# A change to a kernel

A Trainium2 kernel in raw Bass. Each change is traced through the code before it is run; then its result is given, and at the end why.

## The inputs

From the reference program:

~~~python
kernel_name = 'mk_xattn_seq_d1_seqx_r2_432b35'
~~~

The reference program's inputs, by name, type and shape:

~~~text
x: float32 [16, 256, 512]
ctx_1024: float32 [16, 256, 512]
fside_BxSx2_0: float32 [16, 256, 2]
fside_BxS2x2_0: float32 [16, 256, 2]
mask_BxS2_bf1: bool [16, 256]
L0_xattn_q_norm_g: float32 [512]
L0_xattn_q_norm_b: float32 [512]
L0_xattn_kv_norm_g: float32 [512]
L0_xattn_kv_norm_b: float32 [512]
L0_xattn_in_proj_w: float32 [1536, 512]
L0_xattn_in_proj_b: float32 [1536]
L0_xattn_out_proj_w: float32 [512, 512]
L0_xattn_out_proj_b: float32 [512]
L0_xattn_spatial_scale: float32 [16]
L0_xattn_spatial_offset: float32 [16]
L0_xattn_mlp_norm_g: float32 [512]
L0_xattn_mlp_norm_b: float32 [512]
L0_xattn_mlp_w1: float32 [2048, 512]
L0_xattn_mlp_b1: float32 [2048]
L0_xattn_mlp_w2: float32 [512, 2048]
L0_xattn_mlp_b2: float32 [512]
~~~

## The kernel

This version passes the check below. Parts that the changes do not touch are left out, as marked.

~~~python
from contextlib import ExitStack
import concourse.bass as bass
from concourse import mybir
F32 = mybir.dt.float32
F32R = mybir.dt.float32r
BF16 = mybir.dt.bfloat16
F16 = mybir.dt.float16
U8 = mybir.dt.uint8
ALU = mybir.AluOpType
ACT = mybir.ActivationFunctionType
P = 128
LN_EPS = 1e-05
P_SCALE = 2.0 ** 14
HI, LO = 0, 1
PASSES = ((HI, HI), (HI, LO), (LO, HI))
PV_PASSES = ((0, 0), (0, 1), (0, 2), (1, 0), (1, 1))
class Signal:
    def __init__(self, sem, step=1):
        self.sem, self.step, self.count = sem, step, 0
class Queue:
    def __init__(self):
        self.ops, self.seen = [], {}
    def wait(self, *marks):
        for mark in marks:
            if mark is None:
                continue
            signal, value = mark
            if self.seen.get(id(signal), 0) < value:
                self.seen[id(signal)] = value
                self.ops.append(lambda e, s=signal.sem, v=value: e.wait_ge(s, v))
    def do(self, make, signal=None):
        if signal is None:
            self.ops.append(make)
            return None
        signal.count += signal.step
        self.ops.append(lambda e, s=signal: make(e).then_inc(s.sem, s.step))
        return signal, signal.count
    def run(self, engine):
        for op in self.ops:
            op(engine)
def build_block(nc, x, ctx, tok_xy, q_xy, mask, w_qkv, w_o, w_1, w_2, cols, b_o, b_2, sp_scale, sp_offset, out, x1_dram):
    B, L, D = x.shape
    T = ctx.shape[1]
    H = sp_scale.shape[1]
    HD = D // H
    FF = w_1.shape[1]
    KT = D // P
    LC, TC = L // P, T // P
    HG, HPG = H // 4, 4
    MT = FF // P
    N_ITEMS = B * H
    GROUP_TOK = 512
    N_GROUPS = B * L // GROUP_TOK
    GT = GROUP_TOK // P
    SCORE_SCALE = float(HD) ** -0.5
    assert (L, T, D, HD, KT, HG) == (256, 256, 512, 32, 4, 4)
    es = ExitStack()
    with es:
        ARENA, ARENA_END = 16512, 229344
        at, top = {}, [ARENA]
        def sb(name, shape, dt, off=None):
            size = mybir.dt.size(dt)
            for n in shape[1:]:
                size *= n
            if off is None:
                off = top[0]
                top[0] += (size + 31) // 32 * 32
                assert top[0] <= ARENA_END, (name, top[0])
            at[name] = off
            return nc.alloc_sbuf_tensor_at(name, shape, dt, offset=off)
        ident = sb("ident", [P, P], F32)
        cols_sb = sb("cols", [P, cols.shape[1]], F32)
        scale_neg = sb("scale_neg", [P, H], F32)
        offset_sb = sb("offset", [P, H], F32)
        q_neg = sb("q_neg", [P, B * LC * 2], F32)
        gq = sb("gq", [P, KT], F32)
        bias_qkv = sb("bias_qkv", [P, 12], F32)
# ... lines 78 to 82 left out
        b_o_sb = sb("b_o", [P, D], F32)
        SOFT_RING, PT_RING, STACK_RING = 7, 6, 3
# ... lines 85 to 88 left out
        w_qkv_sb = sb("w_qkv_sb", [P, 2, KT, 3 * D], F32R)
        xT = sb("xT", [P, 2, 2, 2, KT, L], F32R)
        raw = sb("raw", [P, 4, D], F32)
        tok_rows = sb("tok_rows", [P, 2, T], F32)
        sq = sb("sq", [P, LC, T], F32)
        stack = sb("stack", [P, STACK_RING, HPG, 2, L], F32R)
        qk_parts = sb("qk_parts", [P, 3, 2, L], F32R)
        v_rest = sb("v_rest", [P, D], F32)
        soft = sb("soft", [P, SOFT_RING, LC, T], F32)
        pT = sb("pT", [P, PT_RING, 2, TC * L], F16)
        v_parts = sb("v_parts", [P, 2, TC, 3, D], BF16)
        dist = sb("dist", [P, 2, LC, T], F32)
        attnT = sb("attnT", [P, 2, 2, HG, L], F32R)
        w_o_sb = sb("w_o_sb", [P, 2, KT, D], F32R)
        mask_u8 = sb("mask_u8", [P, T], U8)
        mask_row = sb("mask_row", [P, 2, T], F32)
        CHUNKS, CHUNK = MT // 4, 4
        chunk_bytes = 2 * KT * CHUNK * P * 4
        w_1_sb = [sb(f"w_1_{c}", [P, 2, KT, CHUNK * P], F32R, at["w_qkv_sb"] + c * chunk_bytes) for c in range(CHUNKS)]
        w_2_at = (at["stack"] + chunk_bytes // 2, at["soft"], at["soft"] + chunk_bytes, at["w_o_sb"])
# ... lines 109 to 113 left out
        x1_g = [sb(f"x1_g{g}", [P, GT, D], F32, off) for g, off in enumerate((at["raw"], at["soft"] + 2 * chunk_bytes))]
# ... lines 115 to 122 left out
        def bank(name):
            return es.enter_context(nc.psum_tensor(name, [P, 512], F32))
        ps_s = [bank("ps_s0"), bank("ps_s1")]
        ps_pt = [bank("ps_pt0"), bank("ps_pt1")]
        ps_pv = bank("ps_pv")
        ps_tr = bank("ps_tr")
        ps_qk = bank("ps_qk")
        ps_vo = bank("ps_vo")
        def sig(name, step=1):
            return Signal(es.enter_context(nc.semaphore(name)), step)
        def dsig(name):
            return sig(name, 16)
        pe, act, dve, pool, sp = Queue(), Queue(), Queue(), Queue(), Queue()
        s_cols, s_small, s_bo = dsig("s_cols"), dsig("s_small"), dsig("s_bo")
        cols_in = sp.do(lambda e: e.dma_start(cols_sb[:], cols), s_cols)
        small_in = None
        for dst, src in ((scale_neg[:], sp_scale.to_broadcast([P, H])), (offset_sb[:], sp_offset.to_broadcast([P, H])),
                         (q_neg[:], q_xy)):
            small_in = sp.do(lambda e, d=dst, s=src: e.dma_start(d, s), s_small)
        bo_in = sp.do(lambda e: e.dma_start(b_o_sb[:], b_o.to_broadcast([P, D])), s_bo)
        G_Q, B_Q, G_KV, B_KV, B_IN, G_M, B_M, B_1 = 0, 4, 8, 12, 16, 28, 32, 36
        s_id, s_cst = sig("s_id"), sig("s_cst")
        pool.wait(pool.do(lambda e: e.memset(ident[:], 0.0), s_id))
        ident_done = pool.do(lambda e: e.affine_select(out=ident[:], in_=ident[:], compare_op=ALU.not_equal, fill=1.0,
                                                       base=0, pattern=[[-1, P]], channel_multiplier=1), s_id)
        pool.wait(ident_done)
        ones_done = pool.do(lambda e: e.memset(stack[96:97, :, :, 0, :].bitcast(F32), 1.0), s_id)
        pool.wait(ones_done)
        half_done = pool.do(lambda e: e.memset(neg_half[:], -0.5), s_id)
        dve.wait(cols_in, small_in)
        dve.do(lambda e: e.tensor_scalar(scale_neg[:], scale_neg[:], -1.0, None, ALU.mult), s_cst)
        gq_done = dve.do(lambda e: e.tensor_scalar(gq[:], cols_sb[:, G_Q:G_Q + KT], SCORE_SCALE, None, ALU.mult), s_cst)
        consts_done = dve.do(lambda e: e.tensor_scalar(q_neg[:], q_neg[:], -1.0, None, ALU.mult), s_cst)
        s_w = [dsig("s_w0"), dsig("s_w1")]
        s_w_hi, s_w_lo, s_bmm, s_bcol = sig("s_w_hi"), sig("s_w_lo"), sig("s_bmm"), sig("s_bcol")
        stages = (raw[:], soft[:, 0:4, :, :].rearrange("p a b c -> p a (b c)"))
        w_lo_done = {}
        bmm_done = None
        def weight_parts(sec, k):
            if sec < 3:
                return [w_qkv_sb[:, part, k, sec * D:(sec + 1) * D] for part in (HI, LO)]
            return [w_o_sb[:, part, k, :] for part in (HI, LO)]
        for sec in range(4):
            stage = stages[sec % 2]
            src = w_o if sec == 3 else w_qkv[:, sec * D:(sec + 1) * D]
            sp.wait(w_lo_done.get(sec - 2), bmm_done if sec >= 2 else None)
            w_in = sp.do(lambda e, d=stage, s=src.rearrange("(k p) n -> p k n", p=P): e.dma_start(d, s), s_w[sec % 2])
            if sec < 3:
                b_ln = B_Q if sec == 0 else B_KV
                pe.wait(w_in, cols_in)
                for m in range(KT):
                    for k in range(KT):
                        mm = lambda e, m=m, k=k, sec=sec, st=stage, b=b_ln: e.matmul(
                            ps_tr[:, sec * KT + m:sec * KT + m + 1], st[:, k, m * P:(m + 1) * P],
                            cols_sb[:, b + k:b + k + 1], start=(k == 0), stop=(k == KT - 1))
                        last = pe.do(mm, s_bmm if (m, k) == (KT - 1, KT - 1) else None)
                bmm_done = last
            act.wait(w_in, gq_done)
            dve.wait(w_in)
            for k in range(KT):
                hi, lo = weight_parts(sec, k)
                g = {0: gq[:, k:k + 1], 3: 1.0}.get(sec, cols_sb[:, G_KV + k:G_KV + k + 1])
                hi_done = act.do(lambda e, o=hi, i=stage[:, k, :], g=g: e.activation(o, i, ACT.Copy, scale=g), s_w_hi)
                dve.wait(hi_done, gq_done)
                w_lo_done[sec] = dve.do(lambda e, o=lo, i=stage[:, k, :], g=g, h=hi: e.scalar_tensor_tensor(
                    out=o, in0=i, scalar=g, in1=h.bitcast(F32), op0=ALU.mult, op1=ALU.subtract), s_w_lo)
        stage_free = (w_lo_done[3], w_lo_done[2], bmm_done)
        dve.wait(bmm_done)
        dve.wait(dve.do(lambda e: e.tensor_tensor(bias_qkv[:], ps_tr[:, 0:12], cols_sb[:, B_IN:B_IN + 12], ALU.add), s_bcol))
        bcol_done = dve.do(lambda e: e.tensor_scalar(bias_qkv[:, 0:KT], bias_qkv[:, 0:KT], SCORE_SCALE, None, ALU.mult), s_bcol)
        s_raw = [dsig(f"s_raw{i}") for i in range(4)]
        s_st, s_ag, s_ve, s_rs, s_ap = sig("s_st"), sig("s_ag"), sig("s_ve"), sig("s_rs"), sig("s_ap")
        s_xtr, s_xhi, s_xlo = sig("s_xtr"), sig("s_xhi"), sig("s_xlo")
        s_qk, s_qkhi, s_qklo = sig("s_qk"), sig("s_qkhi"), sig("s_qklo")
        s_stack = [dsig(f"s_stack{i}") for i in range(4)]
        s_v, s_va, s_vr, s_vb, s_vc = [sig(n) for n in ("s_v", "s_va", "s_vr", "s_vb", "s_vc")]
# ... lines 199 to 204 left out
        done = {}
        FIRST_USE = ("xlo_last", "qklo_last", "vo_free", "vc_last", "x1st_last", "gy_last")
        def got(*key):
            if key not in done and (key[0] in FIRST_USE or any(i < 0 for i in key[1:])):
                return None
            return done[key]
        CTX, X = 1, 0
        x_rows = x.rearrange("b (c p) d -> (b c) p d", p=P)
        c_rows = ctx.rearrange("b (c p) d -> (b c) p d", p=P)
        def load_tile(b, i):
            src = (x_rows if i < 2 else c_rows)[b * 2 + i % 2]
            sp.wait(got("xtr", b - 1, i), *(stage_free if b == 0 else ()))
            done["raw", b, i] = sp.do(lambda e: e.dma_start(raw[:, i, :], src), s_raw[i])
        def load_geometry(b):
            sp.wait(got("sq", b - 1))
            done["xy", b] = sp.do(lambda e, b=b: e.dma_start(
                tok_rows[:], tok_xy[b:b + 1].to_broadcast([P, 2, T])), s_xy)
            sp.wait(got("mrow_conv", b - 1))
            done["mask", b] = sp.do(lambda e, b=b: e.dma_start(mask_u8[96:97, :], mask[b:b + 1, :]), s_mu)
        def norm_stats(b, i):
            dve.wait(got("raw", b, i), got("ap", b - 1, i), got("rstd", b - 1, i // 2))
            st = dve.do(lambda e: e.bn_stats(stats[:, i, :], raw[:, i, :]), s_st)
            dve.wait(st)
            done["ag", b, i] = dve.do(lambda e: e.bn_aggr(mean_var[:, i, :], stats[:, i, :]), s_ag)
        def norm_eps(b, which):
            pair = slice(2 * which, 2 * which + 2)
            dve.wait(got("ag", b, 2 * which + 1), got("rstd", b - 1, which))
            done["ve", b, which] = dve.do(lambda e: e.tensor_scalar(
                var_eps[:, pair], mean_var[:, pair, 1], LN_EPS, None, ALU.add), s_ve)
        def norm_rstd(b, which):
            pair = slice(2 * which, 2 * which + 2)
            pool.wait(got("ve", b, which), half_done, got("ap", b - 1, 2 * which + 1))
            done["rstd", b, which] = pool.do(lambda e: e.tensor_tensor(rstd[:, pair], var_eps[:, pair], neg_half[:, pair], ALU.pow), s_rs)
        def norm_apply(b, i):
            dve.wait(got("rstd", b, i // 2))
            done["ap", b, i] = dve.do(lambda e: e.tensor_scalar(
                raw[:, i, :], raw[:, i, :], mean_var[:, i, 0:1], rstd[:, i:i + 1], ALU.subtract, ALU.mult), s_ap)
        def x_transpose(b, i):
            pe.wait(got("ap", b, i), got("xlo_last"), ident_done, bcol_done)
            for k in range(KT):
                tr = lambda e, i=i, k=k: e.transpose(ps_tr[:, k * P:(k + 1) * P], raw[:, i, k * P:(k + 1) * P], ident[:])
                last = pe.do(tr, s_xtr if k == KT - 1 else None)
            done["xtr", b, i] = last
# ... lines 248 to 255 left out
            done["xlo", b, i] = done["xlo_last",] = dve.do(lambda e, o=lo, s=src, h=hi: e.tensor_tensor(
                o, s, h.bitcast(F32), ALU.subtract), s_xlo)
        def qk_steps(G, which):
            b, hg = divmod(G, HG)
            ring = b % 2
            steps = []
            for k in range(KT):
                for wp, xp in PASSES:
                    first, last = (k, wp, xp) == (0, 0, 0), (k, wp, xp) == (KT - 1,) + PASSES[-1]
                    col = which * D + hg * P
                    mm = lambda e, k=k, wp=wp, xp=xp, f=first, l=last, c=col: e.matmul(
                        ps_qk[:, which * L:(which + 1) * L], w_qkv_sb[:, wp, k, c:c + P], xT[:, ring, which, xp, k, :], start=f, stop=l)
                    def step(mm=mm, f=first, l=last):
                        if f:
                            pe.wait(got("xlo", b, 2 * which + 1), got("qklo_last"), w_lo_done[1])
                        r = pe.do(mm, s_qk if l else None)
                        if l:
                            done["qk", G, which] = r
                    steps.append(step)
            return steps
        def qk_split(G):
# ... lines 277 to 280 left out
                his = slice(0, 2) if which else slice(1, 3)
                hi_of.append(qk_parts[:, his, which, :])
                lo_of.append(qk_parts[:, 2 if which else 0, which, :])
            act.wait(got("qk", G, 1), got("stack", G - 1), bcol_done)
            for which in range(2):
                twice = src[which].rearrange("p (o l) -> p o l", o=1).to_broadcast([P, 2, L])
                hi_done = act.do(lambda e, o=hi_of[which], i=twice, c=col[which]: e.activation(o, i, ACT.Identity, bias=c), s_qkhi)
            dve.wait(hi_done)
            for which in range(2):
                done["qklo", G] = done["qklo_last",] = dve.do(
# ... lines 291 to 302 left out
        def mask_steps(b):
            row, src = mask_row[96:97, b % 2, :], mask_u8[96:97, :]
            dve.wait(got("mask", b), got("stack", 4 * (b - 1) - 1))
            m1 = dve.do(lambda e: e.tensor_scalar(row, src, 0.0, -3.0e38, ALU.is_equal, ALU.mult), s_mrow)
            done["mrow_conv", b] = m1
            dve.wait(m1)
            done["mrow", b] = dve.do(lambda e: e.tensor_scalar(row, row, 3.0e38, None, ALU.mult), s_mrow)
        def v_steps(b, tt):
            ring = b % 2
            steps = []
            for k in range(KT):
                for xp, wp in PASSES:
                    first, last = (k, xp, wp) == (0, 0, 0), (k, xp, wp) == (KT - 1,) + PASSES[-1]
                    mm = lambda e, k=k, wp=wp, xp=xp, f=first, l=last: e.matmul(
                        ps_vo[:], xT[:, ring, 1, xp, k, tt * P:(tt + 1) * P], w_qkv_sb[:, wp, k, 2 * D:3 * D], start=f, stop=l)
                    def step(mm=mm, f=first, l=last):
                        if f:
                            pe.wait(got("xlo", b, 3), got("vo_free"), w_lo_done[2])
                        r = pe.do(mm, s_v if l else None)
                        if l:
                            done["vproj", b, tt] = r
                    steps.append(step)
            return steps
        def v_split(b, tt):
            first = v_parts[:, b % 2, tt, 0, :]
            act.wait(got("vproj", b, tt), got("pv", 4 * (b - 2) + 3))
            va = act.do(lambda e: e.activation(first, ps_vo[:], ACT.Copy), s_va)
            dve.wait(va, got("vc_last"))
            done["vr", b, tt] = done["vo_free",] = dve.do(lambda e: e.tensor_tensor(v_rest[:], ps_vo[:], first, ALU.subtract), s_vr)
        def v_second(b, tt):
            act.wait(got("vr", b, tt))
            done["vb", b, tt] = act.do(lambda e: e.activation(v_parts[:, b % 2, tt, 1, :], v_rest[:], ACT.Copy), s_vb)
        def v_third(b, tt):
            pool.wait(got("vb", b, tt))
            done["v", b, tt] = done["vc_last",] = pool.do(lambda e: e.tensor_tensor(
                v_parts[:, b % 2, tt, 2, :], v_rest[:], v_parts[:, b % 2, tt, 1, :], ALU.subtract), s_vc)
        def dist_square(b, c):
            act.wait(got("xy", b), consts_done, got("d2", b - 1), got("bias", H * (b - 1) - 1))
            for lc in range(LC):
                dst = (dist[:, b % 2, lc, :], sq[:, lc, :])[c]
                col = (b * LC + lc) * 2 + c
                done["sq", b] = act.do(lambda e, o=dst, q=col: e.activation(o, tok_rows[:, c, :], ACT.Square, bias=q_neg[:, q:q + 1]), s_sq)
        def dist_sum(b):
            dve.wait(got("sq", b))
            d = dist[:, b % 2, :, :]
            done["d2", b] = dve.do(lambda e: e.tensor_tensor(d, d, sq[:], ALU.add), s_d2)
        def dist_floor(b):
            dve.wait(got("d2", b))
            d = dist[:, b % 2, :, :]
            done["d2max", b] = dve.do(lambda e: e.tensor_scalar(d, d, 0.0, None, ALU.max), s_d2)
        def dist_sqrt(b):
            d = dist[:, b % 2, :, :]
            act.wait(got("d2max", b))
            done["dist", b] = act.do(lambda e: e.activation(d, d, ACT.Sqrt), s_dist)
        def bias_tile(i):
            b, h = divmod(i, H)
            pool.wait(got("dist", b), got("t", i - SOFT_RING), consts_done, *(stage_free if i < SOFT_RING else ()))
            done["bias", i] = pool.do(lambda e: e.tensor_scalar(
                soft[:, i % SOFT_RING, :, :], dist[:, b % 2, :, :], scale_neg[:, h:h + 1], offset_sb[:, h:h + 1], ALU.mult, ALU.add), s_bias)
        def scores(i):
            b, h = divmod(i, H)
            ring, j = (i // 4) % STACK_RING, i % 4
            pe.wait(got("stack", i // 4), got("max", i - 2))
            for lc in range(LC):
                mm = lambda e, lc=lc: e.matmul(ps_s[i % 2][:, lc * T:(lc + 1) * T], stack[0:97, ring, j, 0, lc * P:(lc + 1) * P],
                                               stack[0:97, ring, j, 1, :], start=True, stop=True)
                r = pe.do(mm, s_score if lc == LC - 1 else None)
            done["score", i] = r
        def score_max(i):
            dve.wait(got("score", i), got("bias", i), got("exp", i - SOFT_RING))
            for lc in range(LC):
                done["max", i] = done["max", i, lc] = dve.do(lambda e, lc=lc: e.tensor_tensor_reduce(
                    soft[:, i % SOFT_RING, lc, :], ps_s[i % 2][:, lc * T:(lc + 1) * T], soft[:, i % SOFT_RING, lc, :], -1.0, 3.0e38,
                    ALU.add, ALU.min, neg_max[:, i % SOFT_RING, lc:lc + 1]), s_max)
# ... lines 377 to 383 left out
        def inverse(i):
            dve.wait(got("exp", i), got("norm", i - SOFT_RING))
            done["inv", i] = dve.do(lambda e: e.reciprocal(row_inv[:, i % SOFT_RING, :], row_sum[:, i % SOFT_RING, :]), s_inv)
        def normalise(i):
            pool.wait(got("inv", i))
            for lc in range(LC):
                done["norm", i] = pool.do(lambda e, lc=lc: e.tensor_scalar(
                    soft[:, i % SOFT_RING, lc, :], soft[:, i % SOFT_RING, lc, :], row_inv[:, i % SOFT_RING, lc:lc + 1], P_SCALE, ALU.mult, ALU.mult), s_norm)
# ... lines 392 to 399 left out
        def p_parts(i):
            hi, lo = pT[:, i % PT_RING, 0, :], pT[:, i % PT_RING, 1, :]
            act.wait(got("t", i), got("pv", (i - PT_RING) // 4) if i >= PT_RING else None)
            hi_done = act.do(lambda e: e.activation(hi, ps_pt[i % 2][:], ACT.Copy), s_pthi)
            dve.wait(hi_done)
            done["ptlo", i] = dve.do(lambda e: e.tensor_tensor(lo, ps_pt[i % 2][:], hi, ALU.subtract), s_ptlo)
        ROUNDS = [(tc, pp, vp) for tc in range(TC) for pp, vp in PV_PASSES]
# ... lines 407 to 416 left out
            done["pv", G] = r
        def attn_scale(G):
            hg = G % HG
            dve.wait(got("pv", G), got("alo", G - 1), bcol_done)
            done["y", G] = dve.do(lambda e: e.tensor_scalar(
                attn_y[:], ps_pv[:, 0:L], 1.0 / P_SCALE, bias_qkv[:, 2 * KT + hg:2 * KT + hg + 1], ALU.mult, ALU.add), s_y)
        def attn_hi(G):
            b, hg = divmod(G, HG)
            act.wait(got("y", G), got("oproj", b - 2, 1))
            done["ahi", G] = act.do(lambda e: e.activation(attnT[:, b % 2, HI, hg, :], attn_y[:], ACT.Copy), s_ahi)
        def attn_lo(G):
            b, hg = divmod(G, HG)
            pool.wait(got("ahi", G))
            done["alo", G] = pool.do(lambda e: e.tensor_tensor(
                attnT[:, b % 2, LO, hg, :], attn_y[:], attnT[:, b % 2, HI, hg, :].bitcast(F32), ALU.subtract), s_alo)
        def o_steps(b, tt):
            steps = []
            for k in range(KT):
                for ap_, wp in PASSES:
                    first, last = (k, ap_, wp) == (0, 0, 0), (k, ap_, wp) == (KT - 1,) + PASSES[-1]
                    mm = lambda e, k=k, wp=wp, ap_=ap_, f=first, l=last: e.matmul(
                        ps_vo[:], attnT[:, b % 2, ap_, k, tt * P:(tt + 1) * P], w_o_sb[:, wp, k, :], start=f, stop=l)
                    def step(mm=mm, f=first, l=last):
                        if f:
                            pe.wait(got("alo", 4 * b + 3), got("vo_free"), w_lo_done[3])
                        r = pe.do(mm, s_o if l else None)
                        if l:
                            done["oproj", b, tt] = r
                    steps.append(step)
            return steps
        def load_residual(b, tt):
            sp.wait(got("x1st_last"))
            done["res", b, tt] = sp.do(lambda e: e.dma_start(x1_t[:], x_rows[b * 2 + tt]), s_res)
        def add_residual(b, tt):
            dve.wait(got("oproj", b, tt), got("res", b, tt))
            r = done["vo_free",] = dve.do(lambda e: e.tensor_tensor(x1_t[:], ps_vo[:], x1_t[:], ALU.add), s_x1)
            sp.wait(r)
            done["x1st", b, tt] = done["x1st_last",] = sp.do(lambda e: e.dma_start(x1_dram[b * 2 + tt], x1_t[:]), s_x1st)
        s_w1, s_w2 = [dsig(f"s_w1_{c}") for c in range(CHUNKS)], [dsig(f"s_w2_{c}") for c in range(CHUNKS)]
# ... lines 456 to 464 left out
        LAST_G, LAST_B, LAST_I = B * HG - 1, B - 1, B * H - 1
        def w1_load(c):
            sp.wait(got("qk", LAST_G, 1), got("vproj", LAST_B, 1))
            done["w1in", c] = sp.do(lambda e: e.dma_start(
                w_1_raw[c][:],
                w_1[:, c * CHUNK * P:(c + 1) * CHUNK * P].rearrange("(k p) n -> p k n", p=P)), s_w1[c])
        def w1_hi(c, k):
            act.wait(got("w1in", c))
            done["w1hi", c, k] = act.do(lambda e: e.activation(
                w_1_sb[c][:, HI, k, :], w_1_raw[c][:, k, :], ACT.Copy), s_w1hi)
        def w1_lo(c, k):
            dve.wait(got("w1hi", c, k))
            done["w1lo", c] = dve.do(lambda e: e.tensor_tensor(
                w_1_sb[c][:, LO, k, :], w_1_raw[c][:, k, :], w_1_sb[c][:, HI, k, :].bitcast(F32), ALU.subtract), s_w1lo)
        def w2_load(c):
            sp.wait(got(*(("score", LAST_I - HPG), ("pv", LAST_G), ("pv", LAST_G), ("oproj", LAST_B, 1))[c]))
            done["w2in", c] = sp.do(lambda e: e.dma_start(
                w_2_raw[c][:],
                w_2[c * CHUNK * P:(c + 1) * CHUNK * P, :].rearrange("(m p) n -> p m n", p=P)), s_w2[c])
# ... lines 484 to 491 left out
        def b2_load():
            sp.wait(got("bias", LAST_I))
            done["b2in",] = sp.do(lambda e: e.dma_start(b_2_sb[:], b_2.to_broadcast([P, D])), s_b2)
        def g_load(g):
            for i in range(GT):
                sp.wait(*[got("x1st", 2 * g + 1, tt) for tt in range(2)], got("gst", g - 2, i),
                        *(got("xtr", LAST_B, n) for n in range(4)) if g == 0 else (got("pv", LAST_G), got("bias", LAST_I)))
                done["gin", g, i] = sp.do(lambda e, i=i: e.dma_start(x1_g[g % 2][:, i, :], x1_dram[g * GT + i]), s_g[g % 2 * 4 + i])
        def g_bias(g, i):
            pool.wait(got("gin", g, i), bo_in)
            tile = x1_g[g % 2][:, i, :]
            done["gbo", g, i] = pool.do(lambda e: e.tensor_tensor(tile, tile, b_o_sb[:], ALU.add), s_gbo)
        def g_stats(g, i):
            dve.wait(got("gbo", g, i), *(got("gap", g - 1, n) for n in range(GT)), *(got("ap", LAST_B, n) for n in range(4)))
            st = dve.do(lambda e: e.bn_stats(stats[:, i, :], x1_g[g % 2][:, i, :]), s_gst)
            dve.wait(st)
            done["gag", g] = dve.do(lambda e: e.bn_aggr(mean_var[:, i, :], stats[:, i, :]), s_gag)
        def g_eps(g):
            dve.wait(got("gag", g), got("rstd", LAST_B, CTX), got("rstd", LAST_B, X))
            done["gve", g] = dve.do(lambda e: e.tensor_scalar(var_eps[:], mean_var[:, :, 1], LN_EPS, None, ALU.add), s_gve)
        def g_rstd(g):
            pool.wait(got("gve", g))
            done["grs", g] = pool.do(lambda e: e.tensor_tensor(rstd[:], var_eps[:], neg_half[:], ALU.pow), s_grs)
        def g_apply(g, i):
            prev = (g, i - 2) if i >= 2 else (g - 1, i + 2)
            dve.wait(got("grs", g), got("glo", *prev), got("sq", LAST_B), got("d2", LAST_B))
            done["gap", g, i] = dve.do(lambda e: e.tensor_scalar(
                x1_n[:, i % 2, :], x1_g[g % 2][:, i, :], mean_var[:, i, 0:1], rstd[:, i:i + 1], ALU.subtract, ALU.mult), s_gap)
        def g_transpose(g, i):
            bank = ps_tr if g == 0 else ps_pv
            pe.wait(got("gap", g, i), got("gy_last"), got("xlo_last"), got("y", LAST_G) if g else None)
            for k in range(KT):
                tr = lambda e, k=k: e.transpose(bank[:, k * P:(k + 1) * P], x1_n[:, i % 2, k * P:(k + 1) * P], ident[:])
                done["gtr", g, i] = pe.do(tr, s_gtr if k == KT - 1 else None)
# ... lines 526 to 540 left out
        def g_bias2(g, i):
            pool.wait(got("gap", g, i), got("b2in"))
            tile = x1_g[g % 2][:, i, :]
            done["xb", g, i] = pool.do(lambda e: e.tensor_tensor(tile, tile, b_2_sb[:], ALU.add), s_xb)
# ... lines 545 to 581 left out
        def mlp_side(s):
            g, m = divmod(s, MT)
            if g == 0:
                for c, first in ((2, 5), (3, 9)):
                    for k in (2 * (m - first), 2 * (m - first) + 1):
                        if 0 <= k < KT:
                            w1_hi(c, k)
                            w1_lo(c, k)
                if CHUNK < m:
                    w2_split(m - 1)
            if g == 1 and m == 0:
                w2_split(MT - 1)
            if 8 <= m < 12:
                g_bias2(g, m - 8)
            if g + 1 < N_GROUPS:
                if m == 4:
                    g_load(g + 1)
                if m in (6, 7):
                    g_bias(g + 1, 2 * (m - 6))
                    g_bias(g + 1, 2 * (m - 6) + 1)
                if m in (7, 8):
                    g_stats(g + 1, 2 * (m - 7))
                    g_stats(g + 1, 2 * (m - 7) + 1)
                if m == 9:
                    g_eps(g + 1)
                    g_rstd(g + 1)
                if m == 10:
                    g_apply(g + 1, 0)
                    g_apply(g + 1, 1)
                if 12 <= m < 14:
                    g_apply(g + 1, m - 10)
                if 11 <= m < 15:
                    g_transpose(g + 1, m - 11)
                    g_affine(g + 1, m - 11)
                    g_parts(g + 1, m - 11)
# ... lines 617 to 624 left out
                mlp_side(s)
        fill_vo, fill_qk = [], []
        ITEM, GROUP, BATCH = 1, HPG, H
        def fill(queue, n):
            for step in queue[:n]:
                step()
            del queue[:n]
        TILES = (2, 3, 0, 1)
        def tiles(first, step):
            return [(BATCH, first + 4 * n, lambda b, i=i: step(b, i)) for n, i in enumerate(TILES)]
        def halves(first, step, apart=4):
            return [(BATCH, first + apart * n, lambda b, n=n: step(b, n)) for n in range(2)]
        schedule = [
            (ITEM, -1, scores),
            (ITEM, 0, score_max),
            (ITEM, 2, inverse),
            (ITEM, 5, p_parts),
            (GROUP, -7, qk_split),
            (GROUP, -7, stack_copies),
            *halves(-10, v_split),
            *halves(30, add_residual),
            *tiles(-25, x_parts),
            (GROUP, 11, attn_scale),
            (ITEM, 1, exps),
            *halves(-9, v_second),
            (GROUP, 12, attn_hi),
            *tiles(-36, norm_stats),
            (BATCH, -31, lambda b: norm_eps(b, CTX)),
# ... lines 653 to 660 left out
            (BATCH, -2, dist_sqrt),
            (ITEM, 3, normalise),
            (ITEM, -1, bias_tile),
            *halves(-8, v_third),
            (GROUP, 12, attn_lo),
            (ITEM, 4, p_transpose),
            (GROUP, 9, attend),
            (GROUP, -10, lambda G: fill_qk.extend(qk_steps(G, 0) + qk_steps(G, 1))),
            *halves(-13, lambda b, tt: fill_vo.extend(v_steps(b, tt))),
            *halves(27, lambda b, tt: fill_vo.extend(o_steps(b, tt))),
            *tiles(-26, x_transpose),
            *tiles(-41, load_tile),
            (BATCH, -17, load_geometry),
            (BATCH, 20, lambda b: load_residual(b, 0)),
            (BATCH, 30, lambda b: load_residual(b, 1)),
        ]
        QK_FILL, VO_FILL = (6, 0, 12, 6), (5, 2, 0, 5)
        overlap = {}
        def once(slot, step, *args):
            overlap.setdefault(slot + N_ITEMS, []).append((step, args))
        once(-28, g_load, 0)
        for i in range(GT):
            once(-24 + i, g_bias, 0, i)
            once(-23 + i, g_stats, 0, i)
        once(-19, g_eps, 0)
        once(-18, g_rstd, 0)
        for i in range(GT):
            once((-17, -16, -9, -7)[i], g_apply, 0, i)
            once(-12 + 2 * i, g_transpose, 0, i)
            once(-11 + 2 * i, g_affine, 0, i)
            once(-10 + 2 * i, g_parts, 0, i)
        for c in range(CHUNKS):
            once(-11 + 2 * c, w1_load, c)
        for k in range(KT):
            for c in range(2):
                once(-7 + KT * c + k, w1_hi, c, k)
                once(-6 + KT * c + k, w1_lo, c, k)
        once(-4, w2_load, 0)
        for m in range(CHUNK):
            once(1 + m, w2_split, m)
        once(-2, mlp_up, 0)
        once(-1, mlp_up, 1)
        once(2, mlp_gelu, 0)
        once(2, mlp_gelu, 1)
        once(3, mlp_up, 2)
        once(3, mlp_gelu, 2)
        once(6, w2_load, 1)
        once(6, w2_load, 2)
        once(6, b2_load)
        once(18, w2_load, 3)
        FIRST_MLP_SLOT, FIRST_MLP_STEP = 5, 5
        LAST_SLOT = N_ITEMS - H + 35
        for slot in range(min(first for _, first, _ in schedule), LAST_SLOT):
            for every, first, step in schedule:
                k, rest = divmod(slot - first, every)
                if rest == 0 and 0 <= k < N_ITEMS // every:
                    step(k)
            for step, args in overlap.get(slot, ()):
                step(*args)
            fill(fill_qk, QK_FILL[slot % HPG])
            fill(fill_vo, VO_FILL[slot % HPG])
# ... lines 722 to 734 left out
def kernel(**inputs):
# ... lines 736 to 740 left out
    B, L, D = x.shape
    def columns(v):
        return v.reshape(-1, P).T
# ... lines 744 to 762 left out
    for name, v in lay.items():
        arrays[f"in_{name}"] = np.ascontiguousarray(v)
        aps.append(nc.dram_tensor(f"in_{name}", v.shape, mybir.dt.from_np(v.dtype), kind="ExternalInput").ap())
    out = nc.dram_tensor("out_0", x.shape, F32, kind="ExternalOutput").ap()
    x1 = nc.dram_tensor("x1_scratch", (B * L // P, P, D), F32).ap()
# ... lines 768 to 770 left out
~~~

## The check

Each version is built for the chip and then run in the instruction-level simulator with its race detector on. The run must end, and the outputs must be finite and agree with the reference within bounds. A version can fail by a data race, a semaphore race, a deadlock, NaN or inf, wrong values, a read of memory that it has not written, or a refusal by the build. The simulator fills memory that was never written with NaN and refuses most reads of bytes that still belong to an earlier tile.

## Change 1, to the kernel above

~~~diff
--- before.py
+++ after.py
@@ -102,6 +102,9 @@
         w_o_sb = sb("w_o_sb", [P, 2, KT, D], F32R)
         mask_u8 = sb("mask_u8", [P, T], U8)
         mask_row = sb("mask_row", [P, 2, T], F32)
+        w_stage = [sb(f"w_stage{i}", [P, KT, D], F32, off) for i, off in enumerate((at["attnT"], at["attnT"] + KT * D * 4, at["pT"]))]
+        bias_row = sb("bias_row", [P, 3, D], F32, at["v_parts"])
+        bias_w = sb("bias_w", [P, 3 * KT], F32, at["bias_row"] + 3 * D * 4)
         CHUNKS, CHUNK = MT // 4, 4
         chunk_bytes = 2 * KT * CHUNK * P * 4
         w_1_sb = [sb(f"w_1_{c}", [P, 2, KT, CHUNK * P], F32R, at["w_qkv_sb"] + c * chunk_bytes) for c in range(CHUNKS)]
@@ -135,13 +138,9 @@
         pe, act, dve, pool, sp = Queue(), Queue(), Queue(), Queue(), Queue()
         s_cols, s_small, s_bo = dsig("s_cols"), dsig("s_small"), dsig("s_bo")
         cols_in = sp.do(lambda e: e.dma_start(cols_sb[:], cols), s_cols)
-        small_in = None
-        for dst, src in ((scale_neg[:], sp_scale.to_broadcast([P, H])), (offset_sb[:], sp_offset.to_broadcast([P, H])),
-                         (q_neg[:], q_xy)):
-            small_in = sp.do(lambda e, d=dst, s=src: e.dma_start(d, s), s_small)
-        bo_in = sp.do(lambda e: e.dma_start(b_o_sb[:], b_o.to_broadcast([P, D])), s_bo)
         G_Q, B_Q, G_KV, B_KV, B_IN, G_M, B_M, B_1 = 0, 4, 8, 12, 16, 28, 32, 36
         s_id, s_cst = sig("s_id"), sig("s_cst")
+        SMALL = ((scale_neg[:], sp_scale.to_broadcast([P, H])), (offset_sb[:], sp_offset.to_broadcast([P, H])), (q_neg[:], q_xy))
         pool.wait(pool.do(lambda e: e.memset(ident[:], 0.0), s_id))
         ident_done = pool.do(lambda e: e.affine_select(out=ident[:], in_=ident[:], compare_op=ALU.not_equal, fill=1.0,
                                                        base=0, pattern=[[-1, P]], channel_multiplier=1), s_id)
@@ -149,47 +148,8 @@
         ones_done = pool.do(lambda e: e.memset(stack[96:97, :, :, 0, :].bitcast(F32), 1.0), s_id)
         pool.wait(ones_done)
         half_done = pool.do(lambda e: e.memset(neg_half[:], -0.5), s_id)
-        dve.wait(cols_in, small_in)
-        dve.do(lambda e: e.tensor_scalar(scale_neg[:], scale_neg[:], -1.0, None, ALU.mult), s_cst)
+        dve.wait(cols_in)
         gq_done = dve.do(lambda e: e.tensor_scalar(gq[:], cols_sb[:, G_Q:G_Q + KT], SCORE_SCALE, None, ALU.mult), s_cst)
-        consts_done = dve.do(lambda e: e.tensor_scalar(q_neg[:], q_neg[:], -1.0, None, ALU.mult), s_cst)
-        s_w = [dsig("s_w0"), dsig("s_w1")]
-        s_w_hi, s_w_lo, s_bmm, s_bcol = sig("s_w_hi"), sig("s_w_lo"), sig("s_bmm"), sig("s_bcol")
-        stages = (raw[:], soft[:, 0:4, :, :].rearrange("p a b c -> p a (b c)"))
-        w_lo_done = {}
-        bmm_done = None
-        def weight_parts(sec, k):
-            if sec < 3:
-                return [w_qkv_sb[:, part, k, sec * D:(sec + 1) * D] for part in (HI, LO)]
-            return [w_o_sb[:, part, k, :] for part in (HI, LO)]
-        for sec in range(4):
-            stage = stages[sec % 2]
-            src = w_o if sec == 3 else w_qkv[:, sec * D:(sec + 1) * D]
-            sp.wait(w_lo_done.get(sec - 2), bmm_done if sec >= 2 else None)
-            w_in = sp.do(lambda e, d=stage, s=src.rearrange("(k p) n -> p k n", p=P): e.dma_start(d, s), s_w[sec % 2])
-            if sec < 3:
-                b_ln = B_Q if sec == 0 else B_KV
-                pe.wait(w_in, cols_in)
-                for m in range(KT):
-                    for k in range(KT):
-                        mm = lambda e, m=m, k=k, sec=sec, st=stage, b=b_ln: e.matmul(
-                            ps_tr[:, sec * KT + m:sec * KT + m + 1], st[:, k, m * P:(m + 1) * P],
-                            cols_sb[:, b + k:b + k + 1], start=(k == 0), stop=(k == KT - 1))
-                        last = pe.do(mm, s_bmm if (m, k) == (KT - 1, KT - 1) else None)
-                bmm_done = last
-            act.wait(w_in, gq_done)
-            dve.wait(w_in)
-            for k in range(KT):
-                hi, lo = weight_parts(sec, k)
-                g = {0: gq[:, k:k + 1], 3: 1.0}.get(sec, cols_sb[:, G_KV + k:G_KV + k + 1])
-                hi_done = act.do(lambda e, o=hi, i=stage[:, k, :], g=g: e.activation(o, i, ACT.Copy, scale=g), s_w_hi)
-                dve.wait(hi_done, gq_done)
-                w_lo_done[sec] = dve.do(lambda e, o=lo, i=stage[:, k, :], g=g, h=hi: e.scalar_tensor_tensor(
-                    out=o, in0=i, scalar=g, in1=h.bitcast(F32), op0=ALU.mult, op1=ALU.subtract), s_w_lo)
-        stage_free = (w_lo_done[3], w_lo_done[2], bmm_done)
-        dve.wait(bmm_done)
-        dve.wait(dve.do(lambda e: e.tensor_tensor(bias_qkv[:], ps_tr[:, 0:12], cols_sb[:, B_IN:B_IN + 12], ALU.add), s_bcol))
-        bcol_done = dve.do(lambda e: e.tensor_scalar(bias_qkv[:, 0:KT], bias_qkv[:, 0:KT], SCORE_SCALE, None, ALU.mult), s_bcol)
         s_raw = [dsig(f"s_raw{i}") for i in range(4)]
         s_st, s_ag, s_ve, s_rs, s_ap = sig("s_st"), sig("s_ag"), sig("s_ve"), sig("s_rs"), sig("s_ap")
         s_xtr, s_xhi, s_xlo = sig("s_xtr"), sig("s_xhi"), sig("s_xlo")
@@ -211,9 +171,56 @@
         CTX, X = 1, 0
         x_rows = x.rearrange("b (c p) d -> (b c) p d", p=P)
         c_rows = ctx.rearrange("b (c p) d -> (b c) p d", p=P)
+        SEC_Q, SEC_K, SEC_V, SEC_O = range(4)
+        STAGE = {SEC_Q: 1, SEC_K: 0, SEC_V: 2, SEC_O: 0}
+        s_w = [dsig(f"s_w{sec}") for sec in range(4)]
+        s_w_hi, s_w_lo = sig("s_w_hi"), sig("s_w_lo")
+        s_brow, s_brow_sb, s_bcol_in, s_bcol = sig("s_brow"), sig("s_brow_sb"), dsig("s_bcol_in"), sig("s_bcol")
+        ps_brow = {SEC_Q: ps_s[0], SEC_K: ps_s[1], SEC_V: ps_pt[0]}
+        def small_load():
+            for dst, src in SMALL:
+                small_in = sp.do(lambda e, d=dst, s=src: e.dma_start(d, s), s_small)
+            done["bo",] = sp.do(lambda e: e.dma_start(b_o_sb[:], b_o.to_broadcast([P, D])), s_bo)
+            dve.wait(small_in)
+            dve.do(lambda e: e.tensor_scalar(scale_neg[:], scale_neg[:], -1.0, None, ALU.mult), s_cst)
+            done["small",] = dve.do(lambda e: e.tensor_scalar(q_neg[:], q_neg[:], -1.0, None, ALU.mult), s_cst)
+        def weight_load(sec):
+            src = w_o if sec == SEC_O else w_qkv[:, sec * D:(sec + 1) * D]
+            sp.wait(*(got("wlo", SEC_K), got("brow", SEC_K)) if sec == SEC_O else ())
+            done["win", sec] = sp.do(lambda e: e.dma_start(w_stage[STAGE[sec]][:], src.rearrange("(k p) n -> p k n", p=P)), s_w[sec])
+        def weight_bias(sec):
+            pe.wait(got("win", sec), cols_in)
+            b_ln = B_Q if sec == SEC_Q else B_KV
+            for k in range(KT):
+                mm = lambda e, k=k: e.matmul(
+                    ps_brow[sec][0:1, :], cols_sb[:, b_ln + k:b_ln + k + 1],
+                    w_stage[STAGE[sec]][:, k, :].rearrange("p (m q) -> p q m", m=KT), start=(k == 0), stop=(k == KT - 1))
+                done["brow", sec] = pe.do(mm, s_brow if k == KT - 1 else None)
+            act.wait(got("brow", sec))
+            row = bias_row[0:1, sec, :]
+            copied = act.do(lambda e: e.activation(row, ps_brow[sec][0:1, :], ACT.Copy), s_brow_sb)
+            sp.wait(copied)
+            done["bcol_in", sec] = sp.do(lambda e: e.dma_start(bias_w[:, sec * KT:(sec + 1) * KT], row), s_bcol_in)
+        def bias_column(sec):
+            part = slice(sec * KT, (sec + 1) * KT)
+            dve.wait(got("bcol_in", sec))
+            r = dve.do(lambda e: e.tensor_tensor(bias_qkv[:, part], bias_w[:, part], cols_sb[:, B_IN + sec * KT:B_IN + (sec + 1) * KT], ALU.add), s_bcol)
+            if sec == SEC_Q:
+                dve.wait(r)
+                r = dve.do(lambda e: e.tensor_scalar(bias_qkv[:, part], bias_qkv[:, part], SCORE_SCALE, None, ALU.mult), s_bcol)
+            done["bcol", sec] = r
+        def weight_split(sec, k):
+            raw_w = w_stage[STAGE[sec]][:, k, :]
+            hi, lo = [w_o_sb[:, part, k, :] if sec == SEC_O else w_qkv_sb[:, part, k, sec * D:(sec + 1) * D] for part in (HI, LO)]
+            g = {SEC_Q: gq[:, k:k + 1], SEC_O: 1.0}.get(sec, cols_sb[:, G_KV + k:G_KV + k + 1])
+            act.wait(got("win", sec), gq_done)
+            hi_done = act.do(lambda e: e.activation(hi, raw_w, ACT.Copy, scale=g), s_w_hi)
+            dve.wait(hi_done)
+            done["wlo", sec] = dve.do(lambda e: e.scalar_tensor_tensor(
+                out=lo, in0=raw_w, scalar=g, in1=hi.bitcast(F32), op0=ALU.mult, op1=ALU.subtract), s_w_lo)
         def load_tile(b, i):
             src = (x_rows if i < 2 else c_rows)[b * 2 + i % 2]
-            sp.wait(got("xtr", b - 1, i), *(stage_free if b == 0 else ()))
+            sp.wait(got("xtr", b - 1, i))
             done["raw", b, i] = sp.do(lambda e: e.dma_start(raw[:, i, :], src), s_raw[i])
         def load_geometry(b):
             sp.wait(got("sq", b - 1))
@@ -240,7 +247,7 @@
             done["ap", b, i] = dve.do(lambda e: e.tensor_scalar(
                 raw[:, i, :], raw[:, i, :], mean_var[:, i, 0:1], rstd[:, i:i + 1], ALU.subtract, ALU.mult), s_ap)
         def x_transpose(b, i):
-            pe.wait(got("ap", b, i), got("xlo_last"), ident_done, bcol_done)
+            pe.wait(got("ap", b, i), got("xlo_last"), ident_done)
             for k in range(KT):
                 tr = lambda e, i=i, k=k: e.transpose(ps_tr[:, k * P:(k + 1) * P], raw[:, i, k * P:(k + 1) * P], ident[:])
                 last = pe.do(tr, s_xtr if k == KT - 1 else None)
@@ -267,7 +274,7 @@
                         ps_qk[:, which * L:(which + 1) * L], w_qkv_sb[:, wp, k, c:c + P], xT[:, ring, which, xp, k, :], start=f, stop=l)
                     def step(mm=mm, f=first, l=last):
                         if f:
-                            pe.wait(got("xlo", b, 2 * which + 1), got("qklo_last"), w_lo_done[1])
+                            pe.wait(got("xlo", b, 2 * which + 1), got("qklo_last"), got("wlo", SEC_Q), got("wlo", SEC_K))
                         r = pe.do(mm, s_qk if l else None)
                         if l:
                             done["qk", G, which] = r
@@ -281,7 +288,7 @@
                 his = slice(0, 2) if which else slice(1, 3)
                 hi_of.append(qk_parts[:, his, which, :])
                 lo_of.append(qk_parts[:, 2 if which else 0, which, :])
-            act.wait(got("qk", G, 1), got("stack", G - 1), bcol_done)
+            act.wait(got("qk", G, 1), got("stack", G - 1), got("bcol", SEC_Q), got("bcol", SEC_K))
             for which in range(2):
                 twice = src[which].rearrange("p (o l) -> p o l", o=1).to_broadcast([P, 2, L])
                 hi_done = act.do(lambda e, o=hi_of[which], i=twice, c=col[which]: e.activation(o, i, ACT.Identity, bias=c), s_qkhi)
@@ -317,7 +324,7 @@
                         ps_vo[:], xT[:, ring, 1, xp, k, tt * P:(tt + 1) * P], w_qkv_sb[:, wp, k, 2 * D:3 * D], start=f, stop=l)
                     def step(mm=mm, f=first, l=last):
                         if f:
-                            pe.wait(got("xlo", b, 3), got("vo_free"), w_lo_done[2])
+                            pe.wait(got("xlo", b, 3), got("vo_free"), got("wlo", SEC_V))
                         r = pe.do(mm, s_v if l else None)
                         if l:
                             done["vproj", b, tt] = r
@@ -325,7 +332,7 @@
             return steps
         def v_split(b, tt):
             first = v_parts[:, b % 2, tt, 0, :]
-            act.wait(got("vproj", b, tt), got("pv", 4 * (b - 2) + 3))
+            act.wait(got("vproj", b, tt), got("pv", 4 * (b - 2) + 3), got("bcol_in", SEC_V) if b == 0 else None)
             va = act.do(lambda e: e.activation(first, ps_vo[:], ACT.Copy), s_va)
             dve.wait(va, got("vc_last"))
             done["vr", b, tt] = done["vo_free",] = dve.do(lambda e: e.tensor_tensor(v_rest[:], ps_vo[:], first, ALU.subtract), s_vr)
@@ -337,7 +344,7 @@
             done["v", b, tt] = done["vc_last",] = pool.do(lambda e: e.tensor_tensor(
                 v_parts[:, b % 2, tt, 2, :], v_rest[:], v_parts[:, b % 2, tt, 1, :], ALU.subtract), s_vc)
         def dist_square(b, c):
-            act.wait(got("xy", b), consts_done, got("d2", b - 1), got("bias", H * (b - 1) - 1))
+            act.wait(got("xy", b), got("small"), got("d2", b - 1), got("bias", H * (b - 1) - 1))
             for lc in range(LC):
                 dst = (dist[:, b % 2, lc, :], sq[:, lc, :])[c]
                 col = (b * LC + lc) * 2 + c
@@ -356,7 +363,7 @@
             done["dist", b] = act.do(lambda e: e.activation(d, d, ACT.Sqrt), s_dist)
         def bias_tile(i):
             b, h = divmod(i, H)
-            pool.wait(got("dist", b), got("t", i - SOFT_RING), consts_done, *(stage_free if i < SOFT_RING else ()))
+            pool.wait(got("dist", b), got("t", i - SOFT_RING), got("small"))
             done["bias", i] = pool.do(lambda e: e.tensor_scalar(
                 soft[:, i % SOFT_RING, :, :], dist[:, b % 2, :, :], scale_neg[:, h:h + 1], offset_sb[:, h:h + 1], ALU.mult, ALU.add), s_bias)
         def scores(i):
@@ -417,7 +424,7 @@
             done["pv", G] = r
         def attn_scale(G):
             hg = G % HG
-            dve.wait(got("pv", G), got("alo", G - 1), bcol_done)
+            dve.wait(got("pv", G), got("alo", G - 1), got("bcol", SEC_V))
             done["y", G] = dve.do(lambda e: e.tensor_scalar(
                 attn_y[:], ps_pv[:, 0:L], 1.0 / P_SCALE, bias_qkv[:, 2 * KT + hg:2 * KT + hg + 1], ALU.mult, ALU.add), s_y)
         def attn_hi(G):
@@ -438,7 +445,7 @@
                         ps_vo[:], attnT[:, b % 2, ap_, k, tt * P:(tt + 1) * P], w_o_sb[:, wp, k, :], start=f, stop=l)
                     def step(mm=mm, f=first, l=last):
                         if f:
-                            pe.wait(got("alo", 4 * b + 3), got("vo_free"), w_lo_done[3])
+                            pe.wait(got("alo", 4 * b + 3), got("vo_free"), got("wlo", SEC_O))
                         r = pe.do(mm, s_o if l else None)
                         if l:
                             done["oproj", b, tt] = r
@@ -498,7 +505,7 @@
                         *(got("xtr", LAST_B, n) for n in range(4)) if g == 0 else (got("pv", LAST_G), got("bias", LAST_I)))
                 done["gin", g, i] = sp.do(lambda e, i=i: e.dma_start(x1_g[g % 2][:, i, :], x1_dram[g * GT + i]), s_g[g % 2 * 4 + i])
         def g_bias(g, i):
-            pool.wait(got("gin", g, i), bo_in)
+            pool.wait(got("gin", g, i), got("bo"))
             tile = x1_g[g % 2][:, i, :]
             done["gbo", g, i] = pool.do(lambda e: e.tensor_tensor(tile, tile, b_o_sb[:], ALU.add), s_gbo)
         def g_stats(g, i):
@@ -625,6 +632,8 @@
                 mlp_side(s)
         fill_vo, fill_qk = [], []
         ITEM, GROUP, BATCH = 1, HPG, H
+        def v_fill(b, tt):
+            fill_vo.extend(v_steps(b, tt))
         def fill(queue, n):
             for step in queue[:n]:
                 step()
@@ -634,6 +643,8 @@
             return [(BATCH, first + 4 * n, lambda b, i=i: step(b, i)) for n, i in enumerate(TILES)]
         def halves(first, step, apart=4):
             return [(BATCH, first + apart * n, lambda b, n=n: step(b, n)) for n in range(2)]
+        def v_halves(first, step):
+            return [(BATCH, first + 4 * n, lambda b, n=n: step(b, n) if b else None) for n in range(2)]
         schedule = [
             (ITEM, -1, scores),
             (ITEM, 0, score_max),
@@ -641,12 +652,12 @@
             (ITEM, 5, p_parts),
             (GROUP, -7, qk_split),
             (GROUP, -7, stack_copies),
-            *halves(-10, v_split),
+            *v_halves(-10, v_split),
             *halves(30, add_residual),
             *tiles(-25, x_parts),
             (GROUP, 11, attn_scale),
             (ITEM, 1, exps),
-            *halves(-9, v_second),
+            *v_halves(-9, v_second),
             (GROUP, 12, attn_hi),
             *tiles(-36, norm_stats),
             (BATCH, -31, lambda b: norm_eps(b, CTX)),
@@ -661,12 +672,12 @@
             (BATCH, -2, dist_sqrt),
             (ITEM, 3, normalise),
             (ITEM, -1, bias_tile),
-            *halves(-8, v_third),
+            *v_halves(-8, v_third),
             (GROUP, 12, attn_lo),
             (ITEM, 4, p_transpose),
             (GROUP, 9, attend),
             (GROUP, -10, lambda G: fill_qk.extend(qk_steps(G, 0) + qk_steps(G, 1))),
-            *halves(-13, lambda b, tt: fill_vo.extend(v_steps(b, tt))),
+            *v_halves(-13, v_fill),
             *halves(27, lambda b, tt: fill_vo.extend(o_steps(b, tt))),
             *tiles(-26, x_transpose),
             *tiles(-41, load_tile),
@@ -675,47 +686,67 @@
             (BATCH, 30, lambda b: load_residual(b, 1)),
         ]
         QK_FILL, VO_FILL = (6, 0, 12, 6), (5, 2, 0, 5)
-        overlap = {}
+        single = {}
         def once(slot, step, *args):
-            overlap.setdefault(slot + N_ITEMS, []).append((step, args))
-        once(-28, g_load, 0)
+            single.setdefault(slot, []).append((step, args))
+        FIRST_SLOT = -41
+        once(-29, weight_load, SEC_K)
+        once(-29, small_load)
+        once(-28, weight_load, SEC_Q)
+        once(-19, weight_load, SEC_V)
+        once(-12, weight_load, SEC_O)
+        once(-22, weight_bias, SEC_K)
+        once(-14, weight_bias, SEC_Q)
+        once(-7, weight_bias, SEC_V)
+        once(-12, bias_column, SEC_K)
+        once(-8, bias_column, SEC_Q)
+        once(5, bias_column, SEC_V)
+        for k in range(KT):
+            once(-24 + k, weight_split, SEC_K, k)
+            once(-20 + k, weight_split, SEC_Q, k)
+            once(-9 + k, weight_split, SEC_V, k)
+            once(-4 + k, weight_split, SEC_O, k)
+        for tt in range(TC):
+            for slot, step in ((-5, v_fill), (-2, v_split), (-1, v_second), (0, v_third)):
+                once(slot + 4 * tt, step, 0, tt)
+        once(N_ITEMS - 28, g_load, 0)
         for i in range(GT):
-            once(-24 + i, g_bias, 0, i)
-            once(-23 + i, g_stats, 0, i)
-        once(-19, g_eps, 0)
-        once(-18, g_rstd, 0)
+            once(N_ITEMS - 24 + i, g_bias, 0, i)
+            once(N_ITEMS - 23 + i, g_stats, 0, i)
+        once(N_ITEMS - 19, g_eps, 0)
+        once(N_ITEMS - 18, g_rstd, 0)
         for i in range(GT):
-            once((-17, -16, -9, -7)[i], g_apply, 0, i)
-            once(-12 + 2 * i, g_transpose, 0, i)
-            once(-11 + 2 * i, g_affine, 0, i)
-            once(-10 + 2 * i, g_parts, 0, i)
+            once(N_ITEMS + (-17, -16, -9, -7)[i], g_apply, 0, i)
+            once(N_ITEMS - 12 + 2 * i, g_transpose, 0, i)
+            once(N_ITEMS - 11 + 2 * i, g_affine, 0, i)
+            once(N_ITEMS - 10 + 2 * i, g_parts, 0, i)
         for c in range(CHUNKS):
-            once(-11 + 2 * c, w1_load, c)
+            once(N_ITEMS - 11 + 2 * c, w1_load, c)
         for k in range(KT):
             for c in range(2):
-                once(-7 + KT * c + k, w1_hi, c, k)
-                once(-6 + KT * c + k, w1_lo, c, k)
-        once(-4, w2_load, 0)
+                once(N_ITEMS - 7 + KT * c + k, w1_hi, c, k)
+                once(N_ITEMS - 6 + KT * c + k, w1_lo, c, k)
+        once(N_ITEMS - 4, w2_load, 0)
         for m in range(CHUNK):
-            once(1 + m, w2_split, m)
-        once(-2, mlp_up, 0)
-        once(-1, mlp_up, 1)
-        once(2, mlp_gelu, 0)
-        once(2, mlp_gelu, 1)
-        once(3, mlp_up, 2)
-        once(3, mlp_gelu, 2)
-        once(6, w2_load, 1)
-        once(6, w2_load, 2)
-        once(6, b2_load)
-        once(18, w2_load, 3)
+            once(N_ITEMS + 1 + m, w2_split, m)
+        once(N_ITEMS - 2, mlp_up, 0)
+        once(N_ITEMS - 1, mlp_up, 1)
+        once(N_ITEMS + 2, mlp_gelu, 0)
+        once(N_ITEMS + 2, mlp_gelu, 1)
+        once(N_ITEMS + 3, mlp_up, 2)
+        once(N_ITEMS + 3, mlp_gelu, 2)
+        once(N_ITEMS + 6, w2_load, 1)
+        once(N_ITEMS + 6, w2_load, 2)
+        once(N_ITEMS + 6, b2_load)
+        once(N_ITEMS + 18, w2_load, 3)
         FIRST_MLP_SLOT, FIRST_MLP_STEP = 5, 5
         LAST_SLOT = N_ITEMS - H + 35
-        for slot in range(min(first for _, first, _ in schedule), LAST_SLOT):
+        for slot in range(FIRST_SLOT, LAST_SLOT):
             for every, first, step in schedule:
                 k, rest = divmod(slot - first, every)
                 if rest == 0 and 0 <= k < N_ITEMS // every:
                     step(k)
-            for step, args in overlap.get(slot, ()):
+            for step, args in single.get(slot, ()):
                 step(*args)
             fill(fill_qk, QK_FILL[slot % HPG])
             fill(fill_vo, VO_FILL[slot % HPG])
~~~

### Trace

1. The hunks in order.
 - Arena: three `w_stage` tiles over `attnT` (two) and `pT` (one), `bias_row` over `v_parts`, and `bias_w` just behind `bias_row`. There is no new arena growth.
 - SP start: the small loads move into `small_load`.
 - The setup loop over four sections, `stage_free` and `bcol_done` are removed.
 - New functions: `weight_load`, `weight_bias`, `bias_column`, `weight_split`, `small_load`. New semaphores: `s_w[0..3]`, `s_brow`, `s_brow_sb`, `s_bcol_in`. PSUM rows go to `ps_s[0]`, `ps_s[1]`, `ps_pt[0]`.
 - Waits: `load_tile`, `x_transpose`, `qk_steps`, `qk_split`, `v_steps`, `v_split`, `dist_square`, `bias_tile`, `attn_scale`, `o_steps` and `g_bias` get new or fewer marks.
 - Schedule: the V work of batch 0 leaves the periodic list and runs later; `overlap` becomes `single`, with absolute slots.

2. Bytes. One stage is 4*512*4 = 8192 per partition. `attnT` is 2*2*4*256*4 = 16384, so stages 0 and 1 fill it. `pT` is 6*2*512*2 = 12288, so stage 2 fits. `v_parts` is 2*2*3*512*2 = 12288, one ring half being 6144. `bias_row` is 3*512*4 = 6144, exactly half 0. `bias_w` takes bytes 6144 to 6191, the head of half 1.

3. Does each `got` find its key? K: load at -29, bias at -22, splits -24..-21. Q: load -28, bias -14, splits -20..-17. The first qk steps are queued at -10, after both. `bias_column` runs at -12 and -8, and `qk_split(0)` at -7. V: load -19, splits -9..-6, `v_fill` at -5. Its 12 steps fill as 5, 5, 2 at slots -5, -4, -3, so `v_split` at -2 finds `vproj`. The second half at -1 fills 5, 5, 2 and splits at 2. O: load -12, splits -4..-1, first use 27. No key is missing.

4. Is stage 0 free when O is loaded? `sp.wait(*(got("wlo", SEC_K), got("brow", SEC_K))...)` covers the DVE and PE readers. The ACT readers precede through `dve.wait(hi_done)`. Closed by that line.

5. Are the real owners held off the stages? `attn_hi(0)` at slot 12 waits `y`, a DVE result issued after all weight splits on DVE. ACT's write to `pT` at slot 5 waits `t`, which PE produces from the output of `normalise(0)`; `normalise` waits `inv`, a DVE op queued after the V splits. The PE bias reads of stage 2 precede `t` on PE. (`p_transpose` is left out, so its own waits are unseen, but it transposes that result.)

6. PSUM rows. `ps_s[0]` and `ps_s[1]` are read by ACT at -14 and -22. `scores(0)` waits `stack`, which stems from `qk_split` on ACT afterwards. `ps_pt[0]` is read by ACT at -7, and the first transposes follow softmax work on ACT later. The bias matmul writes 512 fp32 columns, one bank. Output element q*4+m matches `bias_w[q, m]`, so the values land in the intended columns. The DMA pairs a [1,512] source with a [128,4] target of equal count; no printed line refuses that.

7. Removed waits. `gq` needs only `cols_in`. `scale_neg` and `q_neg` are marked by `small`, whose wait is for all three loads (48 on `s_small`). `stage_free` guarded `raw` and `soft`, which are no longer staging areas. `x_transpose` loses `bcol_done` because `ps_tr` no longer holds the bias. All four removals are consistent.

8. The semaphore `s_bcol_in` is one `dsig` shared by three DMAs: K gives mark 16, Q gives 32, V gives 48. The issuing lines are `sp.wait(copied)` and `done["bcol_in", sec] = sp.do(... s_bcol_in)`. The reader is `dve.wait(got("bcol_in", sec))`. For K, DVE waits for 16 at slot -12, while the Q DMA is put on SP at slot -14, before DVE's wait in program order.

9. Does anything order the Q DMA's issue after the K DMA's completion? Q's issue waits `copied`, from ACT, which waits `brow` Q, from PE, which waits `win` Q and `cols_in`. PE's earlier work may wait on DVE results, but DVE's first wait on `s_bcol_in` is the one at -12, later than anything slot -14 can depend on. ACT waits on K's column only in `qk_split` at -7. SP never waits on `s_bcol_in`. So no wait on `s_bcol_in` orders Q's issue after K's completion.

10. Does sharing the SP queue repair that? The Trainium skill's DMA page says completion is not FIFO per issuing engine. It also says that two DMAs in flight on one semaphore can let the wait for the earlier one pass on the later one's increments. If both are in flight, sixteen increments could be a mix from K and Q, while part of `bias_w[:, 4:8]` is unlanded. The wait for 16 would then likely have no unique set of increments. That would be a semaphore race, if no other wait orders the two.

11. Contrast with the other shared DMA semaphores. `s_small` is waited only at its total. `s_raw`, `s_w`, `s_w1` and `s_g` have one per slot, and `s_x1st` is serialised by `sp.wait(got("x1st_last"))`. None has step 9's shape. For Q against V: DVE waits for 32 at -8 and V is issued at -7 after ACT's copy. ACT has then passed `qk_split(0)` at -7, with its waits on `bcol` Q and K, so that pair is ordered.

12. `bias_row` under `v_parts` half 0: `v_split(0, .)` waits `got("bcol_in", SEC_V)`, which is 48, the total. All three DMAs have then landed, so the row reads are finished. Closed.

13. `bias_w` under half 1: `bias_column(SEC_V)` reads bytes 6176..6191 on DVE at the end of slot 5. `v_split(1, 0)` runs at -10+16 = 6 and writes `v_parts[:, 1, 0, 0, :]`, bytes 6144..7167, on ACT. Its waits are `vproj(1,0)` and `pv(-1)`, the latter None. `vproj` finishes with fill 5, 5, 2 at slots 3, 4, 5. Its first step waits `vo_free`, a DVE mark of slot 2, and `xlo`, older still. At slot 6 ACT has before it only `p_parts(1)`, waiting for `t(1)`. No printed wait ahead of this write names the `bcol` V mark. This looks like a second fault, an unordered write after read, though `exps` and `p_transpose` are left out.

14. Ranking. The K/Q semaphore sharing is met at slots -14 and -12, long before the `bias_w` overwrite at 5 and 6. The later data race is possible but reached second. The forecast is a semaphore race on `s_bcol_in`.

Verdict before the run: it fails with a semaphore race (chance of passing: 9 in 100).

### Result

The version failed with a data race.

~~~text
RaceCondition: Single-core race (core 0)
WRITE(v_parts_75) without proper synchronization with prior op READ(bias_w_85) which is DVE instruction #110, but this WRITE is only synchronized with DVE instructions through #97.
Prior Instruction I-4764 : DVE TensorTensor wait:S[s_bcol_in]>=48 out=[dt.float32@bias_qkv_55_set+8:[[12, 128], [1, 4]]] in=[dt.float32@bias_w_85_set+8:[[12, 128], [1, 4]], dt.float32@cols_50_set+24:[[52, 128], [1, 4]]] op=AluOpType.add  update:S[s_bcol]++1
Current Instruction I-1144 : ACT Activation wait:S[s_v]>=3 out=[dt.bfloat16@v_parts_75_set+3072:[[6144, 128], [1, 512]]] in=[dt.float32@ps_vo_set:[[512, 128], [1, 512]], 0, 1, 0] func=ActivationFunctionType.Copy  update:S[s_va]++1
~~~

## Trying a fix

Step 13 found it: the WRITE is `v_split(1, 0)`, waiting `s_v` 3, at bf16 element 3072, byte 6144, where `bias_w` starts. DVE #110 is `bias_column(SEC_V)`; ACT is synchronized only through #97. ACT must wait for that read's `s_bcol` mark. Steps 8 to 10's shared `s_bcol_in` is mended too.

~~~diff
--- before.py
+++ after.py
@@ -176,5 +176,6 @@
         s_w = [dsig(f"s_w{sec}") for sec in range(4)]
         s_w_hi, s_w_lo = sig("s_w_hi"), sig("s_w_lo")
-        s_brow, s_brow_sb, s_bcol_in, s_bcol = sig("s_brow"), sig("s_brow_sb"), dsig("s_bcol_in"), sig("s_bcol")
+        s_brow, s_brow_sb, s_bcol = sig("s_brow"), sig("s_brow_sb"), sig("s_bcol")
+        s_bcol_in = [dsig(f"s_bcol_in{sec}") for sec in range(3)]
         ps_brow = {SEC_Q: ps_s[0], SEC_K: ps_s[1], SEC_V: ps_pt[0]}
         def small_load():
@@ -201,5 +202,5 @@
             copied = act.do(lambda e: e.activation(row, ps_brow[sec][0:1, :], ACT.Copy), s_brow_sb)
             sp.wait(copied)
-            done["bcol_in", sec] = sp.do(lambda e: e.dma_start(bias_w[:, sec * KT:(sec + 1) * KT], row), s_bcol_in)
+            done["bcol_in", sec] = sp.do(lambda e: e.dma_start(bias_w[:, sec * KT:(sec + 1) * KT], row), s_bcol_in[sec])
         def bias_column(sec):
             part = slice(sec * KT, (sec + 1) * KT)
@@ -333,5 +334,5 @@
         def v_split(b, tt):
             first = v_parts[:, b % 2, tt, 0, :]
-            act.wait(got("vproj", b, tt), got("pv", 4 * (b - 2) + 3), got("bcol_in", SEC_V) if b == 0 else None)
+            act.wait(got("vproj", b, tt), got("pv", 4 * (b - 2) + 3), got("bcol" if b else "bcol_in", SEC_V))
             va = act.do(lambda e: e.activation(first, ps_vo[:], ACT.Copy), s_va)
             dve.wait(va, got("vc_last"))
~~~

From batch 1 on, ACT waits for `bias_column(SEC_V)`, queued at slot 5, before writing half 1 at slot 6. The key exists and the wait points backwards, so no deadlock. With separate semaphores, V's mark is 16 and no longer covers K and Q, but ACT already waits for both columns in `qk_split(0)` at -7. Two semaphores are added. A second fault in left-out lines, or in an alias first met later, remains the main risk. Chance of passing: 85 in 100.

The patched version passed the check.

The pass confirms that the report is gone and no further one shows; the patched version was not run on a chip. The wait on the `bcol` V mark cures the fault, at the cost that ACT's batch 1 copy cannot start before the DVE add. The three `s_bcol_in` semaphores were not tested alone, so the run does not prove them needed. Placing `bias_w` outside `v_parts` would be another place to mend.

## Why change 1 failed

The rule, from the message and the code, is that an overwrite by another engine must be ordered after every earlier read of its bytes, by a wait of its own or through other waits and queue order. A wait on the DMA that filled the bytes does not give that order. Before the change the bias sums went from `ps_tr` straight to `bias_qkv`, and no scratch tile for the bias lay over `v_parts`.

A chip would be exposed too: the Trainium skill's architecture overview says engines run in parallel and synchronise only through semaphores. A late add would read value bits as bias.

The trace in hindsight. Step 13 found the reported pair, but step 14 called it only possible and ranked it second.

Step 9 is right that no wait on `s_bcol_in` orders the Q DMA's issue after the K DMA's completion. The error is in the forecast drawn from step 10: it took the two to be in flight together, but `load_tile(1, 3)` follows the K DMA on SP at slot -21, and DVE's wait for it in `norm_stats(1, 3)` at -16 reaches Q's issue through `x_transpose(0, 1)` and the bias matmul at -14. The failing run reported no semaphore race, although that pair is met at slots -14 and -12. The patched version has one semaphore per section.

The printed code showed the certain case: no wait printed in `v_split(1, 0)` names a DVE mark issued as late as slot 5's `bias_column`. A missing order is decided by the marks, whatever the timing.

The left-out lines could not have closed it. In slot 6 only `p_parts(1)` precedes the write on ACT, and its mark `t(1)` comes from slot 5's periodic `p_transpose`. The add is queued after that slot's periodic work, so nothing queued there, `exps` included, can wait for its mark. The `vproj` steps queued after the add do not wait.

To carry over. When scratch tiles are laid over a ring buffer, compute which ring halves each one touches and check that the first owner write to the touched bytes of each half is ordered, directly or through other waits, after all readers of the scratch tile, not only after the DMA that filled it.
